# A change to a kernel

A Trainium2 kernel in raw Bass. Each change is traced through the code before it is run; then its result is given, and at the end why.

## The inputs

From the reference program:

~~~python
kernel_name = 'mk_gnn_resnorm_d2_gnn_r8_9f5202'
~~~

The reference program's inputs, by name, type and shape:

~~~text
x: float32 [6250, 128]
src: int32 [200000]
dst: int32 [200000]
edge_attr_128: float32 [200000, 128]
edge_weight: float32 [200000]
L0_gnn_W1: float32 [128, 128]
L0_gnn_b1: float32 [128]
L0_gnn_W2: float32 [128, 128]
L0_gnn_b2: float32 [128]
L0_gnn_W3: float32 [128, 128]
L0_gnn_b3: float32 [128]
L1_gnn_W1: float32 [128, 128]
L1_gnn_b1: float32 [128]
L1_gnn_W2: float32 [128, 128]
L1_gnn_b2: float32 [128]
L1_gnn_W3: float32 [128, 128]
L1_gnn_b3: float32 [128]
~~~

## The kernel

This version passes the check below. Parts that the changes do not touch are left out, as marked.

~~~python
import math
import numpy as np
import concourse.bass as bass
from concourse import mybir
from contextlib import ExitStack
F32 = mybir.dt.float32
BF16 = mybir.dt.bfloat16
F32R = mybir.dt.float32r
I32 = mybir.dt.int32
ALU = mybir.AluOpType
ACT = mybir.ActivationFunctionType
P = 128
N = 6250
E = 200000
D = 128
NT = -(-N // P)
# ... lines 17 to 19 left out
BLK = P * C4
NB = -(-E // BLK)
EP = NB * BLK
CT = -(-(EP // P) // P)
GS = 10
IS = 7 * GS
IH = NT * IS
SB = 490
BLOCKS = 16
S = BLOCKS * SB
ITS = S // IS
ST = -(-S // P)
SP_ = ST * P
PARTS = 2
NG7 = 7
RING = 7
WIDE = 2
NEAR = 4
NEARC = NEAR * IS
# ... lines 39 to 45 stand in the diff
EPS = 1e-5
DELTA = CUTOFF / (D - 1)
COEFF = -0.5 / (DELTA * DELTA)
EPP = EP // P
KT = -(-EPP // P)
KR = EPP - (KT - 1) * P
KL = E - (P - 1) * EPP
PAIRS = -(-NB // 2)
PBLK = 2 * BLK
width = lambda f: BLK * min(2, NB - 2 * f)
HGRP = 4
groups = [(a, min(a + HGRP, NT)) for a in range(0, NT, HGRP)]
NG = len(groups)
assert 0 < KL < EPP and KL % C4 == 0 and KT % 4 == 1
assert CH + N - 1 <= S and BLOCKS * SB == ITS * IS and NT == NG7 * NG7
# ... lines 61 to 67 stand in the diff
    h_d = scratch("h_rows", (S, D), F32)
    x1_d = scratch("x1_rows", (NP, D), F32)
    run_d = scratch("running_products", (EP + 1, D), F32)
    ONES_ROW = EP
    ef_whole = bass.AP(edge_attr.tensor, 0, [[EPP * D, P], [D, KL], [1, D]])
    ef_most = bass.AP(edge_attr.tensor, 0, [[EPP * D, P - 1], [D, EPP], [1, D]])
    outer = ExitStack()
    with outer:
# ... lines 76 to 79 left out
        def psem(name):
            prep_sems.append(nc.alloc_semaphore(name=name))
            return prep_sems[-1]
# ... lines 83 to 85 left out
        edge_src = sb("edge_src", [P, NB, C4], I32)
        edge_same = sb("edge_same", [P, NB, C4])
        edge_first = sb("edge_first", [P, NB, C4])
        last_row = sb("last_row", [P, NT], I32)
        last_i = sb("last_i", [P, NT], I32)
# ... lines 91 to 95 left out
        fd_i = sb("fd_i", [P, CT], I32)
        part_same, part_new, part_one = sb("part_same", [P, 1]), sb("part_new", [P, 1]), sb("part_one", [P, 1])
        e_row = sb("e_row", [P, 1], I32)
        e_next = sb("e_next", [P, 1], I32)
        s_fd = psem("s_first_in")
# ... lines 101 to 105 left out
        gran = sb_in(shared)("gran", [P, RING, 7, SB], BF16)
# ... lines 107 to 109 left out
        AHEAD = RING - 2
# ... lines 111 to 114 left out
        src_k = edge_src[:].rearrange("p b c -> p (b c)")
        same_k = edge_same[:].rearrange("p b c -> p (b c)")
        first_k = edge_first[:].rearrange("p b c -> p (b c)")
        def load_edges(sp, tile, flat, signal):
            sp.dma_start(tile[0:112], flat[0:112 * EPP].rearrange("(p k) -> p k", k=EPP)).then_inc(signal, 16)
            sp.dma_start(tile[112:P - 1], flat[112 * EPP:(P - 1) * EPP].rearrange("(p k) -> p k", k=EPP)
                         ).then_inc(signal, 16)
            sp.dma_start(tile[P - 1:P, 0:KL], flat[(P - 1) * EPP:E].rearrange("(a k) -> a k", a=1)
                         ).then_inc(signal, 16)
        with ExitStack() as ph:
            sbt = sb_in(ph)
            pcol_i = sbt("pcol_i", [P, 1], I32)
            ones_row = sbt("ones_row", [1, D])
# ... lines 128 to 134 stand in the diff
            rep_lo = sbt("rep_lo", [P, P, GS], BF16)
            rep_hi = sbt("rep_hi", [P, NT + 1], BF16)
            lo_t = sbt("lo_t", [P, SP_], BF16)
            hi_t = sbt("hi_t", [P, SP_, 2], BF16)
# ... lines 139 to 154 stand in the diff
            strict = sbt("strict", [ST, ST])
            chunk_no = sbt("chunk_no", [P, CT], I32)
            fd_parts = sbt("fd_parts", [P, 4, CT], I32)
            fd_f = sbt("fd_f", [P, 4, CT])
            marks = sbt("marks", [P, W2])
            chunk_i = sbt("chunk_i", [P, ST], I32)
            step_w = sbt("step_w", [P, ST])
            cnt = sbt("cnt", [P, ST])
# ... lines 163 to 169 left out
            SPLIT = (0, 1, 4, 8, 12, 16, 20, 24, 28)
            GROUPS = len(SPLIT) - 1
            LASTG = GROUPS - 1
            RB = [-(-c * 4 * IS // P) for c in SPLIT]
            assert RB[GROUPS] <= ST and max(b - a for a, b in zip(RB, RB[1:])) <= RTILES
            RB[GROUPS] = ST
            lo_all = lo_hot[:].rearrange("p r g i s -> p (r g i s)")
# ... lines 177 to 184 stand in the diff
                "p (j k) -> p j k", k=P)
            iota_i = hi_all[:, 4 * EPP:4 * EPP + 2 * P].bitcast(I32)
            number_i = hi_all[:, 4 * EPP + 2 * P:4 * EPP + 2 * (P + ST)].bitcast(I32)
            flat = lo_all
            first_hots = []
            for n, at in ((P, 0), (NT, P), (P, P + NT), (ST, 2 * P + NT)):
# ... lines 191 to 193 left out
            for j in range(GROUPS):
                for tab in range(2):
                    for a in range(RB[j], RB[j + 1], 4):
                        fills.append((j, tab, a, min(a + 4, RB[j + 1])))
            fills_to = [sum(1 for f in fills if f[0] <= j) for j in range(GROUPS)]
            s_num, s_oh, s_marks, s_msb, s_pre = (psem(n) for n in (
                "s_numbers", "s_first_hots", "s_marks", "s_marks_copied", "s_prefix"))
            s_chunk, s_link2, s_hots, s_sum, s_zero = (psem(n) for n in (
# ... lines 202 to 214 stand in the diff
            with nc.Block() as block:
                @block.sync
                def _(sp):
                    sp.wait_ge(s_pads, 1)
                    firsts = dst[0:(E // P) * P].rearrange("(c e) -> c e", e=P)[:, 0:1]
                    starts = dst[EPP:(P - 1) * EPP].rearrange("(p k) -> p k", k=EPP)[:, 0:1]
                    whole = (EP // P) // P
# ... lines 222 to 227 left out
                            "(a b) -> a b", a=1)).then_inc(s_fd, 16)
                    load_edges(sp, e_dst, dst, s_dst)
                    load_edges(sp, src_k, src, s_src)
                    with nc.allow_non_contiguous_dma(reason="first dst of every partition"):
                        sp.dma_start(e_next[0:112], starts[0:112]).then_inc(s_next, 16)
                        sp.dma_start(e_next[112:P - 2], starts[112:P - 2]).then_inc(s_next, 16)
# ... lines 234 to 241 stand in the diff
                    sp.dma_start(wt_d[0:(KT - 1) * P * P].rearrange("(j k p) -> k j p", k=P, p=P), wt_t[:, 0:KT - 1, :]
                                 ).then_inc(s_prep, 16)
                    sp.dma_start(wt_d[(KT - 1) * P * P:EP].rearrange("(k p) -> k p", p=P), wt_t[0:KR, KT - 1, :]
                                 ).then_inc(s_prep, 16)
                    p_tiles = p_d.rearrange("g p i c -> p i g c")
                    sp.wait_ge(s_xpad, 1)
# ... lines 248 to 260 left out
                    sp.wait_ge(s_tf, len(fills))
                    for i in range(24, 28):
                        for u in range(4):
# ... lines 264 to 268 left out
                            if odd and g < AHEAD:
# ... lines 270 to 276 left out
                    sp.wait_ge(s_prep, 16 * 3)
                    sp.wait_ge(s_next, 48)
                    sp.wait_ge(s_xin, 16 * 5)
                @block.gpsimd
                def _(pool):
                    nc.gpsimd.memset(ones_row[:], 1.0)
                    nc.gpsimd.iota(iota_i, [[1, P]], base=0, channel_multiplier=0)
# ... lines 284 to 297 stand in the diff
                def _(dve):
                    links = [0]
                    def link(ins):
                        links[0] += 1
                        ins.then_inc(s_link2, 1)
                        dve.wait_ge(s_link2, links[0])
                    nc.vector.memset(fd_i[:], PADNODE)
                    nc.vector.memset(e_dst[96:P, KL:EPP], PADNODE)
                    nc.vector.memset(src_k[96:P, KL:EPP], PADNODE)
                    nc.vector.memset(e_wt[96:P, KL:EPP], 0.0)
# ... lines 308 to 311 left out
                    nc.vector.memset(ones_f[:], 1.0)
# ... lines 313 to 317 left out
                    link(nc.vector.tensor_copy(pcol[:], pcol_i[:]))
                    link(nc.vector.tensor_scalar(ident[:], iota_f[:], pcol[:, 0:1], None, ALU.is_equal))
                    nc.vector.tensor_copy(ident_b[:], ident[:]).then_inc(s_const, 1)
                    nc.vector.tensor_scalar(neg_tri[:], iota_f[:], pcol[:, 0:1], -1.0, ALU.is_lt, ALU.mult)
                    dve.wait_ge(s_num, 1)
                    nc.vector.tensor_copy(number[:], number_i)
                    dve.wait_ge(s_fd, 48)
                    link(nc.vector.memset(fd_i[0:1, 0:1], PADNODE))
                    nc.vector.tensor_scalar(fd_parts[:, 0, :], fd_i[:], P - 1, None, ALU.bitwise_and)
                    nc.vector.tensor_scalar(fd_parts[:, 1, :], fd_i[:], 7, None, ALU.arith_shift_right)
                    link(nc.vector.tensor_tensor(chunk_no[:], chunk_no[:], fd_i[:], ALU.add))
                    nc.vector.tensor_scalar(fd_parts[:, 2, :], chunk_no[:], P - 1, None, ALU.bitwise_and)
                    link(nc.vector.tensor_scalar(fd_parts[:, 3, :], chunk_no[:], 7, None, ALU.arith_shift_right))
                    link(nc.vector.tensor_copy(fd_f[:], fd_parts[:]))
                    for i, n in enumerate((P, NT, P, ST)):
                        hot = first_hots[i]
                        last = nc.vector.tensor_tensor(hot, fd_f[:, i, :].unsqueeze(2).to_broadcast([P, CT, n]),
# ... lines 335 to 343 stand in the diff
                    dve.wait_ge(s_pre, 1)
                    nc.vector.tensor_tensor_scan(before[:, 0:NT], ones_f[:, 0:NT], banks[3][:, 0:NT], 0.0,
                                                 ALU.mult, ALU.add)
                    link(nc.vector.tensor_tensor_scan(before[:, NT:W2], ones_f[:, 0:ST], banks[3][:, NT:W2], 0.0,
                                                      ALU.mult, ALU.add))
                    link(nc.vector.tensor_tensor(upto[:], before[:], banks[2][:, 0:W2], ALU.add))
                    nc.vector.tensor_copy(chunk_i[:], upto[:, NT:W2]).then_inc(s_chunk, 1)
                    nc.vector.tensor_tensor(step_w[:], number[:], upto[:, NT:W2], ALU.subtract)
                    nc.vector.tensor_tensor(last_i[:], number[:, 0:NT], upto[:, 0:NT], ALU.add)
                    nc.vector.memset(stage[:, 1], 0.0).then_inc(s_zero, 1)
                    nc.vector.tensor_copy(rep_lo[:], iota_f[:].unsqueeze(2).to_broadcast([P, P, GS]))
                    nc.vector.tensor_scalar(rep_hi[:], iota_f[:, 0:NT + 1], 1.0, None, ALU.add)
                    nc.vector.tensor_scalar(strict[:], iota_f[0:ST, 0:ST], pcol[0:ST, 0:1], None, ALU.is_gt)
                    def hots(i, u):
                        r, at = u % 2, bass.ds(i * (4 * IS) + u * IS, IS)
                        lo_of = lo_t[:, at].rearrange("p (g s) -> p g s", g=7)
                        nc.vector.tensor_tensor(lo_hot[:, r], lo_of.unsqueeze(2).to_broadcast([P, 7, P, GS]),
                                                rep_lo[:].unsqueeze(1).to_broadcast([P, 7, P, GS]), ALU.is_equal)
                        pairs_of = (NT + 1) // 2
                        nc.vector.tensor_tensor(hi_hot[:, r].rearrange("p s (h a) -> p s h a", a=2),
                                                hi_t[:, at, :].unsqueeze(2).to_broadcast([P, IS, pairs_of, 2]),
                                                rep_hi[:].rearrange("p (h a) -> p h a", a=2).unsqueeze(1).to_broadcast(
                                                    [P, IS, pairs_of, 2]), ALU.is_equal).then_inc(s_hots, 1)
                    dve.sem_inc(s_fill, 14)
                    def read_rows(j):
                        a, b = RB[j], RB[j + 1]
                        n = b - a
# ... lines 371 to 392 stand in the diff
                        nc.vector.tensor_copy(kc[:], banks[4][0:ST, 0:2 * P].rearrange("r (a c) -> r a c", a=2)
                                              ).then_inc(s_kc, 1)
                        dve.wait_ge(s_kc, 1)
                        nc.vector.tensor_tensor_scan(seg_sum[:], kc[:, 0, :], kc[:, 1, :], 0.0, ALU.mult, ALU.add)
                        nc.vector.tensor_tensor_scan(kept[:], kc[:, 0, :], zeros_r[:], 1.0, ALU.mult, ALU.add)
                        nc.vector.tensor_tensor_scan(row_sum[:], ones_f[0:ST, :], kc[:, 1, :], 0.0, ALU.mult, ALU.add
                                                     ).then_inc(s_seg, 1)
                    def carries():
                        dve.wait_ge(s_tl, 1)
                        nc.vector.tensor_copy(carry_c[:, 0:1], banks[6][0:ST, 0:1])
                        link(nc.vector.tensor_copy(tails[:], banks[5][0:1, 0:2 * ST].rearrange("o (a r) -> o a r", a=2)))
                        nc.vector.tensor_tensor_scan(carry_r[0:1, 1:ST + 1], tails[0:1, 1, :], tails[0:1, 0, :], 0.0,
                                                     ALU.mult, ALU.add).then_inc(s_car, 1)
                    dve.wait_ge(s_te, fills_to[0])
# ... lines 407 to 411 left out
                    for j in range(1, GROUPS):
                        dve.wait_ge(s_te, fills_to[j])
# ... lines 414 to 427 left out
                    link(nc.vector.tensor_copy(carry_c[:, 1:2], banks[6][0:ST, 8:9]))
                    nc.vector.tensor_scalar(pair[:, :, 0], row_sum[:], carry_c[:, 0:1], None, ALU.add)
                    nc.vector.scalar_tensor_tensor(pair[:, :, 1], kept[:], carry_c[:, 1:2], seg_sum[:], ALU.mult,
                                                   ALU.add).then_inc(s_pair, 1)
                    dve.wait_ge(s_pair, 1)
                    link(nc.vector.tensor_scalar(norm_s[:], pair[:, :, 1], 1.0, None, ALU.max))
                    nc.vector.reciprocal(norm_s[:], norm_s[:]).then_inc(s_ndr, 1)
                    dve.wait_ge(s_hist, 1)
                    link(nc.vector.tensor_reduce(norm_src[:], counts.rearrange("p (h s) -> p h s", s=GS),
                                                 mybir.AxisListType.X, ALU.add))
                    link(nc.vector.tensor_scalar(norm_src[:], norm_src[:], 1.0, None, ALU.max))
                    nc.vector.reciprocal(norm_src[:], norm_src[:]).then_inc(s_recip, 1)
                @block.scalar
# ... lines 441 to 451 stand in the diff
                            act.wait_ge(s_tf, f + 1)
                            turned, n = banks[4 + f % TBANKS][:, 0:(b - a) * P], (b - a) * P
                            if tab == 0:
                                nc.scalar.copy(lo_t[:, a * P:b * P], turned).then_inc(s_te, 1)
                            else:
# ... lines 457 to 462 stand in the diff
                        act.wait_ge(s_wtt, g + 1)
                        n = P if b < KT else KR
                        nc.scalar.copy(wt_t[0:n, a:b, :], banks[4 + g % 3][0:n, 0:(b - a) * P].rearrange(
                            "k (j p) -> k j p", p=P)).then_inc(s_wtc, 1)
                    act.wait_ge(s_wt, 48)
                    nc.scalar.activation(first_k, e_wt, ACT.Relu, bias=cutoff[:], scale=-1.0).then_inc(s_short, 1)
                    act.wait_ge(s_short, 1)
                    nc.scalar.activation(first_k, first_k, ACT.Sin, bias=half_pi[:], scale=math.pi / CUTOFF
                                         ).then_inc(s_sin, 1)
                    act.wait_ge(s_sin, 1)
                    nc.scalar.activation(first_k, first_k, ACT.Identity, bias=half[:], scale=0.5)
# ... lines 474 to 477 left out
                    def copy_counts(i, u):
                        act.wait_ge(s_pst[u % 2], i * 32 + 16 * (u // 2 + 1))
                        for g in range(7):
# ... lines 481 to 483 left out
                            nc.scalar.copy(stage[:, u % 2, :, g * GS:(g + 1) * GS],
                                           banks[f % 4][:, 0:GS * NT].rearrange("p (s h) -> p h s", h=NT)
# ... lines 486 to 502 left out
                def _(pe):
# ... lines 504 to 510 left out
                    nc.tensor.matmul(banks[2][:, 0:W2], neg_tri[:], marks[:], start=True, stop=True)
                    nc.tensor.matmul(banks[3][:, 0:W2], ones_f[:], marks[:], start=True, stop=True).then_inc(s_pre, 1)
                    pe.wait_ge(s_const, 1)
                    pe.wait_ge(s_wt, 48)
                    for g in range(-(-KT // 4)):
                        if g >= 3:
                            pe.wait_ge(s_wtc, g - 2)
# ... lines 518 to 520 left out
                                                       e_wt[:, j * P:j * P + n], ident[:])
                        last.then_inc(s_wtt, 1)
                    def add_counts(r, g):
                        return nc.tensor.matmul(counts, ident_b[:], stage[:, r, :, g * GS:(g + 1) * GS],
                                                start=False, stop=False)
                    pe.sem_inc(s_sum, 7)
                    pe.wait_ge(s_zero, 1)
# ... lines 528 to 534 stand in the diff
                            _, tab, a, b = fills[f]
                            if f >= TBANKS:
# ... lines 537 to 543 stand in the diff
                    def turn_counts():
                        pe.wait_ge(s_cnt, 1)
                        pe.wait_ge(s_te, len(fills))
                        nc.tensor.transpose(banks[4][0:ST, 0:P], marks[:, NT:W2], ident[:])
                        nc.tensor.transpose(banks[4][0:ST, P:2 * P], cnt[:], ident[:]).then_inc(s_kt, 1)
                    def ends_of_rows():
                        pe.wait_ge(s_seg, 1)
# ... lines 551 to 554 left out
                    pe.wait_ge(s_wtc, -(-KT // 4))
                    turn_tables(0)
                    def count_steps(i, u):
                        pe.wait_ge(s_hots, i * 4 + (u + 1))
                        for g in range(7):
                            f = u * 7 + g
                            pe.wait_ge(s_ev, i * 28 + (f + 1))
                            for s in range(GS):
                                last = nc.tensor.matmul(banks[f % 4][:, s * NT:(s + 1) * NT], lo_hot[:, u % 2, g, :, s],
                                                        hi_hot[:, u % 2, g * GS + s, 0:NT], start=True, stop=True)
# ... lines 565 to 582 left out
                    nc.tensor.matmul(banks[6][0:ST, 8:9], carry_r[0:1, 0:ST], ones_f[0:1, 0:1], start=True, stop=True
# ... lines 584 to 587 left out
                    nc.tensor.matmul(counts, zero_b[:], stage[:, 1, :, 0:GS], start=False, stop=True).then_inc(s_hist, 1)
        nc.clear_and_free_semaphores(prep_sems)
        nc.all_engine_barrier()
        with ExitStack() as ph:
# ... lines 592 to 594 left out
            wide = sbt("wide", [P, WIDE, 7, SB], F32R)
            by_tile = lambda ring, i, a, b: ring[:, i % RING, :, a * IS:b * IS].rearrange("p i (t s) -> p t i s", s=IS)
            in_runs = lambda i, a, b: wide[:, i % WIDE, a:b, 0:SB].rearrange("p t (i s) -> p t i s", s=IS)
            x_again = sbt("x_again", [P, 2, 7, D])
            kn = sbt("kn", [P, 2, 2, SB])
            seg = sbt("seg", [P, 2, SB])
            scaled = sbt("scaled", [P, SB])
# ... lines 602 to 610 left out
            edge_part = x_again[:].rearrange("p r t d -> p (r t d)")[:, 0:EPP]
            edge_ints = edge_part.bitcast(I32)
# ... lines 613 to 631 left out
            h_rows = h_d.rearrange("(b r) d -> b r d", r=SB)
            x1_rows = x1_d.rearrange("(t p) d -> p t d", p=P)
            def blocks_for(t):
                return min(BLOCKS, -(-(P * t + P - 1 + CH + 1) // SB))
            LATE = next(t for t in range(NT) if blocks_for(t) == BLOCKS)
            assert NT - 7 < LATE < NT
            PARTS_AT = {7: 0, 8: 1, 10: 2, 12: 3, 14: 4}
            assert all(blocks_for(7 * q + 6) <= b - 1 for b, q in PARTS_AT.items())
# ... lines 640 to 646 left out
            class At:
# ... lines 648 to 651 left out
                def parity(self):
                    assert self.step % 2 == 0
                    return self.const % 2
                def ring(self, n):
                    assert self.step % n == 0
# ... lines 657 to 659 left out
                def value(self, mul=1, add=0):
                    c = self.const * mul + add
# ... lines 662 to 671 left out
            with nc.Block() as block:
                @block.sync
                def _(sp):
# ... lines 675 to 696 left out
                    def load_kn(n, b):
                        r = n.parity()
                        sp.dma_start(kn[:, r], kn_rows[:, :, bass.ds(b.value(SB), SB)]).then_inc(s_kn[r], 16)
                    for r in range(2):
                        sp.wait_ge(s_pst[r], 16 * (ITS // 2 + 1))
                    for i in range(AHEAD, RING):
# ... lines 703 to 711 left out
                    for tile, row in zip(b_all, (b1, b2, b3)):
                        sp.dma_start(tile[:], row.rearrange("(a d) -> a d", a=1).to_broadcast([P, D])).then_inc(s_w, 16)
# ... lines 714 to 732 left out
                def _(pool):
                    pool.wait_ge(s_sml, 16 * 3)
                    for t in range(NT):
                        pool.indirect_dma_start(out=pairs[:, t, :], out_offset=None, in_=pair_d,
# ... lines 737 to 739 left out
                    nc.gpsimd.iota(edge_ints, [[1, EPP]], base=0, channel_multiplier=0).then_inc(s_eno, 1)
                    for k in range(1, 4):
                        pool.wait_ge(s_hp, NG7 * k)
                        for t in range(NT):
                            stored = blocks_for(t)
                            if t == 0 or stored != blocks_for(t - 1):
                                for r in range(2):
                                    mine = (BLOCKS * (k - 1) + stored + 1 - r) // 2
                                    pool.wait_ge(s_hst[r], 32 * (mine + 1))
                            pool.indirect_dma_start(out=x_sb[:, t, :], out_offset=None, in_=h_d[0:stored * SB, :],
# ... lines 750 to 752 left out
                def _(act):
                    def copy_h(k, m):
# ... lines 755 to 757 left out
                        nc.scalar.activation(h_out[:, r].rearrange("p t d -> p (t d)"), rbanks[r][:],
                                             ACT.Relu if k < 2 else ACT.Identity).then_inc(s_ho, 1)
                    def store_h(m, b):
# ... lines 761 to 765 left out
                        act.dma_start(of_block[:, 3 * P:SB, :].rearrange("o p d -> (o p) d"),
                                      h_out[4 * P - SB:P, r, 3, :]).then_inc(s_hst[r], 16)
                    def widen(i):
                        if i < 3 * BLOCKS * NG7:
# ... lines 770 to 772 left out
                            nc.scalar.copy(in_runs(i, NEAR, 7), by_tile(gran, i, NEAR, 7)).then_inc(s_wf, 1)
                    def part(k, q):
# ... lines 775 to 777 left out
                        nc.scalar.copy(hps[:, 7 * q:7 * q + 7, 0, :], x_sb[:, 7 * q:7 * q + 7, :]).then_inc(s_p1, 1)
# ... lines 779 to 831 left out
                def _(pe):
                    def granule(k, n, g, i=None):
                        if g == 0:
                            pe.wait_ge(s_scan, n.value(1, 1))
                        y, r = ybanks[n.parity()][:, 0:SB], (n.parity() + g) % WIDE if i is None else i % WIDE
# ... lines 837 to 848 left out
                    def times_w(k, m):
                        pe.wait_ge(s_scaled, m.value(1, 1))
                        pe.wait_ge(s_ho, m.value(1, 1))
                        rows = rbanks[m.parity()]
                        for t, a in enumerate((0, P, 2 * P, SB - P)):
                            last = nc.tensor.matmul(rows[:, t * D:(t + 1) * D], scaled[:, a:a + P], ws[k][:],
# ... lines 855 to 885 left out
                def _(dve):
                    links = [0]
                    def link(ins):
                        links[0] += 1
                        ins.then_inc(s_link3, 1)
                        dve.wait_ge(s_link3, links[0])
                    def post(m, granules=7):
# ... lines 893 to 895 left out
                        nc.vector.tensor_tensor_scan(seg[:, r, :], kn[:, r, 0, :], ybanks[r][:, 0:SB],
                                                     seg[:, 1 - r, SB - 1:SB], ALU.mult, ALU.add).then_inc(s_scan, 1)
                        dve.wait_ge(s_scan, m.value(1, 3))
                        dve.wait_ge(s_z, m.value(1, 1))
                        nc.vector.tensor_tensor(scaled[:], seg[:, r, :], kn[:, r, 1, :], ALU.mult).then_inc(s_scaled, 1)
                    def bias_rows(k, m):
                        dve.wait_ge(s_z, m.value(1, 2))
                        rows = rbanks[m.parity()][:].rearrange("p (t d) -> p t d", d=D)
                        nc.vector.tensor_tensor(rows, rows, b_all[k][:].unsqueeze(1).to_broadcast([P, 4, D]), ALU.add
                                                ).then_inc(s_zrow, 1)
                    def clear_carry(k):
                        if k:
                            dve.wait_ge(s_scaled, BLOCKS * k)
                        nc.vector.memset(seg[:, 1, SB - 1:SB], 0.0).then_inc(s_carry0, 1)
                        dve.wait_ge(s_carry0, k + 1)
                    def scale_h(k, q):
# ... lines 912 to 914 left out
                        nc.vector.tensor_tensor(part, part, norm_src[:, 7 * q:7 * q + 7].unsqueeze(2).to_broadcast([P, 7, D]),
                                                ALU.mult).then_inc(s_hm, 1)
# ... lines 917 to 922 left out
                    def rest_h(k, q):
                        dve.wait_ge(s_p1, NG7 * k + q + 1)
                        nc.vector.tensor_tensor(hps[:, 7 * q:7 * q + 7, 1, :], x_sb[:, 7 * q:7 * q + 7, :],
                                                hps_f[:, 7 * q:7 * q + 7, 0, :], ALU.subtract).then_inc(s_hp, 1)
                    def last_rows():
                        dve.wait_ge(s_pairs, 16 * NT)
                        link(nc.vector.tensor_scalar(has_f[:], pairs[:, :, 1], 0.0, None, ALU.is_gt))
                        nc.vector.tensor_scalar(alt_f[:], has_f[:], float(-ONES_ROW), float(ONES_ROW), ALU.mult, ALU.add)
                        link(nc.vector.scalar_tensor_tensor(has_f[:], pairs[:, :, 0], -1.0, has_f[:], ALU.add, ALU.mult))
                        nc.vector.tensor_tensor(last_row[:], has_f[:], alt_f[:], ALU.add)
                    def edge_work(n, g):
                        if (n, g) == (4, 4):
                            nc.vector.memset(edge_ints[96:P, KL:EPP], PADNODE).then_inc(s_epad, 1)
                        elif (n, g) == (5, 2):
                            dve.wait_ge(s_edge, 48)
                            nc.vector.memset(same_k[:, 0:1], 0.0)
                            nc.vector.tensor_tensor(same_k[:, 1:EPP], edge_ints[:, 1:EPP], edge_ints[:, 0:EPP - 1],
                                                    ALU.is_equal).then_inc(s_esame, 1)
                            nc.vector.tensor_tensor(goes_on[:], e_next[:], edge_ints[:, EPP - 1:EPP], ALU.is_equal
# ... lines 942 to 945 left out
                        elif (n, g) == (5, 5):
                            dve.wait_ge(s_esame, 3)
                            nc.vector.scalar_tensor_tensor(edge_part[:, 1:EPP], same_k[:, 1:EPP], float(2 * 2048),
                                                           edge_part[:, 1:EPP], ALU.mult, ALU.add).then_inc(s_esame, 1)
                        elif (n, g) == (5, 6):
                            dve.wait_ge(s_esame, 4)
                            nc.vector.tensor_reduce(first_new[:], edge_part[:, 1:EPP], mybir.AxisListType.X, ALU.min
                                                    ).then_inc(s_esame, 1)
                        elif (n, g) == (6, 2):
                            dve.wait_ge(s_esame, 5)
                            nc.vector.memset(edge_part[96:P, KL:EPP], 0.0).then_inc(s_epad, 1)
                            nc.vector.tensor_scalar(all_same[:], first_new[:], float(2 * 2048), None, ALU.is_ge)
                            link(nc.vector.tensor_scalar(at_row[:], first_new[:], float(EPP), -1.0, ALU.min, ALU.add))
                            nc.vector.scalar_tensor_tensor(e_row[:], pcol[:], float(EPP), at_row[:], ALU.mult, ALU.add)
                            link(nc.vector.tensor_tensor(part_same[:], all_same[:], goes_on[:], ALU.mult))
                            nc.vector.tensor_tensor(part_new[:], goes_on[:], part_same[:], ALU.subtract)
                            nc.vector.tensor_scalar(part_one[:], goes_on[:], -1.0, 1.0, ALU.mult, ALU.add)
                        elif (n, g) == (6, 3):
                            nc.vector.tensor_scalar(src_k, src_k, float(N - 1), None, ALU.min)
                        elif (n, g) == (9, 3):
                            dve.wait_ge(s_edge, 96)
                            nc.vector.scalar_tensor_tensor(first_k, edge_part, CUTOFF, first_k, ALU.is_lt, ALU.mult
                                                           ).then_inc(s_esame, 1)
                        elif (n, g) == (9, 4):
                            dve.wait_ge(s_esame, 6)
                            nc.vector.tensor_tensor(same_k, same_k, first_k, ALU.mult).then_inc(s_esame, 1)
                        elif (n, g) == (9, 5):
                            dve.wait_ge(s_esame, 7)
                            nc.vector.tensor_tensor(first_k, first_k, same_k, ALU.subtract).then_inc(s_esame, 1)
                    nc.vector.memset(halves[:], 0.5)
                    nc.vector.memset(soft_max[:], SOFT_MAX)
                    nc.vector.tensor_scalar(center[:], pcol[:], -DELTA, None, ALU.mult).then_inc(s_cst, 1)
                    dve.sem_inc(s_scan, 2)
                    def first_bias():
                        dve.wait_ge(s_v, 16 * 4)
                        nc.vector.tensor_scalar(c1_over[:], c1_sb[:], -SOFT_MAX, None, ALU.add)
                        link(nc.vector.tensor_scalar(c1_turned[:], c1_sb[:], -1.0, SOFT_MAX, ALU.mult, ALU.add))
                    def layer_norm(i):
# ... lines 984 to 987 left out
                        nc.vector.tensor_tensor(x_sb[:, a:b, :], x_sb[:, a:b, :], x_again[:, q % 2, a - 7 * q:b - 7 * q],
                                                ALU.add).then_inc(s_ln, 1)
# ... lines 990 to 999 left out
                    def reciprocals(i):
                        a, b = CUTS[i], CUTS[i + 1]
                        dve.wait_ge(s_bn, 2 * NORMS_TO[i])
                        link(nc.vector.tensor_scalar(rstd[:, a:b], mom[:, a:b, 1], EPS, None, ALU.add))
                        nc.vector.reciprocal(rstd[:, a:b], rstd[:, a:b]).then_inc(s_rv, 1)
                    def normalise(i):
                        a, b = STORES[i]
                        dve.wait_ge(s_sd, 1 + (a >= 35) + (a >= LATE))
                        for t in range(a, b):
                            last = nc.vector.tensor_scalar(x_sb[:, t, :], x_sb[:, t, :], mom[:, t, 0:1], rstd[:, t:t + 1],
                                                           ALU.subtract, ALU.mult)
# ... lines 1011 to 1077 left out
        with ExitStack() as ph:
# ... lines 1079 to 1114 left out
            run_rows = run_d[0:EP, :].rearrange("(p k) d -> p k d", k=EPP)
# ... lines 1116 to 1118 left out
            with nc.Block() as block:
# ... lines 1120 to 1156 left out
                def _(pool):
                    for f in range(PAIRS):
                        if f >= U:
                            pool.wait_ge(s_v, f - U + 1)
                        for c in range(width(f) // P):
                            pool.indirect_dma_start(out=hgat[:, f % U, c, :], out_offset=None, in_=x1_d,
# ... lines 1163 to 1167 left out
                    pool.indirect_dma_start(out=fixed[:], out_offset=None, in_=run_d,
# ... lines 1169 to 1171 left out
                    pool.indirect_dma_start(out=run_d, out_offset=bass.IndirectOffsetOnAxis(ap=e_row[:, 0:1], axis=0),
# ... lines 1173 to 1175 left out
                def _(act):
                    def square(f):
                        if f < PAIRS:
                            part = dist[:, f % Q, 0:width(f)]
                            act.wait_ge(s_di[f % Q], 16 * (f // Q + 1))
                            nc.scalar.activation(part, part, ACT.Square, bias=center[:]).then_inc(s_sq4, 1)
# ... lines 1182 to 1186 left out
                    def rest1(f):
                        if f < PAIRS:
# ... lines 1189 to 1192 left out
                            nc.scalar.activation(excess[:, f % R, 0:n], ps1[:, 0:n], ACT.Relu, bias=c1_over[:]
                                                 ).then_inc(s_x14, 1)
                            nc.scalar.activation(a1[:, f % R, 0:n], ps1[:, 0:n], ACT.Relu, bias=c1_turned[:], scale=-1.0
                                                 ).then_inc(s_r1, 1)
                    def exp1(f):
                        if f < PAIRS:
                            l = a1[:, f % R, 0:width(f)]
                            act.wait_ge(s_r1, f + 1)
                            nc.scalar.activation(l, l, ACT.Exp, bias=soft_max[:], scale=-1.0).then_inc(s_e14, 1)
                    def log1(f):
                        if f < PAIRS:
                            l = a1[:, f % R, 0:width(f)]
                            act.wait_ge(s_e14, f + 1)
                            nc.scalar.activation(l, l, ACT.Ln, bias=halves[:], scale=0.5).then_inc(s_l14, 1)
                    def rest2(f):
                        if 0 <= f < PAIRS:
# ... lines 1209 to 1212 left out
                            nc.scalar.activation(a2[:, f % V, 0:n], ps2[f % 2][:, 0:n], ACT.Relu, bias=soft_max[:],
                                                 scale=-1.0).then_inc(s_r2, 1)
                    def exp2(f):
                        if 0 <= f < PAIRS:
                            l = a2[:, f % V, 0:width(f)]
                            act.wait_ge(s_r2, f + 1)
                            nc.scalar.activation(l, l, ACT.Exp, bias=soft_max[:], scale=-1.0).then_inc(s_e24, 1)
                    def log2(f):
                        if 0 <= f < PAIRS:
                            l = a2[:, f % V, 0:width(f)]
                            act.wait_ge(s_e24, f + 1)
                            nc.scalar.activation(l, l, ACT.Ln, bias=halves[:], scale=0.5).then_inc(s_l24, 1)
# ... lines 1225 to 1282 left out
                def _(dve):
                    links = [0]
                    def link(ins):
                        links[0] += 1
                        ins.then_inc(s_link4, 1)
                        dve.wait_ge(s_link4, links[0])
                    def larger(f):
                        if f < PAIRS:
                            z = ps2[f % 2][:, 0:width(f)]
                            dve.wait_ge(s_l24, f + 1)
                            nc.vector.scalar_tensor_tensor(z, z, -LN2, a2[:, f % V, 0:width(f)], ALU.add, ALU.max
                                                           ).then_inc(s_g4, 1)
                    def times_ef(f):
                        if f < PAIRS:
# ... lines 1297 to 1299 left out
                            nc.vector.tensor_tensor(z, z, ef4[:, f % Q, 0:width(f)], ALU.mult).then_inc(s_fin, 1)
                    def products(f):
                        if f < PAIRS:
# ... lines 1303 to 1307 left out
                            nc.vector.tensor_tensor(prod_e[:, f % R, 0:n], hgat[:, f % U, 0:n],
                                                    ps2[f % 2][:, 0:n * D].rearrange("p (c d) -> p c d", d=D), ALU.mult
                                                    ).then_inc(s_v, 1)
                    def run_on(b):
                        if b < NB:
# ... lines 1313 to 1319 left out
                            for c in range(C4):
# ... lines 1321 to 1324 left out
                                nc.vector.tensor_scalar(factors[:, c], before, edge_same[:, b, c:c + 1],
                                                        edge_first[:, b, c:c + 1], ALU.mult, ALU.add).then_inc(s_fac, 1)
                                dve.wait_ge(s_fac, C4 * b + c + 1)
                                nc.vector.tensor_tensor(rows_e[:, r, e, :], factors[:, c], prod_e[:, f % R, e, :], ALU.mult
# ... lines 1329 to 1332 left out
                    link(nc.vector.tensor_copy(c2_hi[:], c2_all[0:96, :]))
                    link(nc.vector.tensor_tensor(c2_rest[:], c2_all[0:96, :], c2_hi[:], ALU.subtract))
# ... lines 1335 to 1352 left out
                    nc.vector.tensor_scalar(fa[:], last, part_same[:, 0:1], None, ALU.mult).then_inc(s_fab, 1)
# ... lines 1354 to 1363 left out
                    nc.vector.tensor_tensor(fixed[:], fixed[:], banks[7][:, 0:P], ALU.mult).then_inc(s_fx, 1)
        with ExitStack() as ph:
# ... lines 1366 to 1384 left out
            with nc.Block() as block:
# ... lines 1386 to 1425 left out
                def _(act):
                    def copy_turned(g):
# ... lines 1428 to 1431 left out
                        nc.scalar.copy(prodT[:, g % 2, 0:cols], banks[g % 2][:, 0:cols]).then_inc(s_ptc, 1)
# ... lines 1433 to 1443 left out
                    def root(g):
                        a, b = groups[g]
                        act.wait_ge(s_l5, 4 * g + 4)
                        nc.scalar.activation(rstd[:, a:b], mom[:, a:b, 1], ACT.Ln, bias=eps5[:]).then_inc(s_lv5, 1)
# ... lines 1448 to 1460 left out
                def _(dve):
                    def biased(g):
                        a, b = groups[g]
                        dve.wait_ge(s_z, g + 1)
                        nc.vector.tensor_tensor(zs[:, a:b, :], banks[2 + g % ZB][:, 0:(b - a) * D].rearrange(
                            "p (t d) -> p t d", d=D), c3_all[:, 0:b - a, :], ALU.add).then_inc(s_zs, 1)
                    def residual(g):
# ... lines 1468 to 1473 left out
                        nc.vector.tensor_tensor(x_sb[:, sl, :], x_sb[:, sl, :], soft[:, sl, :], ALU.add).then_inc(s_l5, 1)
# ... lines 1475 to 1517 left out
~~~

## The check

Each version is built for the chip and then run in the instruction-level simulator with its race detector on. The run must end, and the outputs must be finite and agree with the reference within bounds. A version can fail by a data race, a semaphore race, a deadlock, NaN or inf, wrong values, a read of memory that it has not written, or a refusal by the build. The simulator fills memory that was never written with NaN and refuses most reads of bytes that still belong to an earlier tile. The race detector takes semaphore waits and drains, with what follows from them, as order. Queue order serves between TensorE's matmuls and transposes, except in the row-tile case below; on another engine it does not order a compute instruction's write after an earlier compute instruction's read, whatever the distance. It also counts as data races, when nothing orders them, two engines on one PSUM bank and 32-partition quadrant, reads included; two matmuls from different row tiles of one tiling mode into one bank and quadrant; and two Pool instructions in which different Q7 cores both read or both write the same 16 partitions, the cores being counted from each operand's start partition. A wait on an engine's compute instruction covers its earlier compute instructions. Most reads of SBUF or PSUM bytes last written under another tensor's name are refused, padding included.

## Change 1, to the kernel above

~~~diff
--- before.py
+++ after.py
@@ -39,7 +39,6 @@
 FULL = E // BLK
 TAIL = E - FULL * BLK
 PADNODE = 8191
-SRCBITS = 13
 CUTOFF = 5.0
 LN2 = 0.6931471805599453
 SOFT_MAX = 18.0
@@ -61,7 +60,7 @@
 def gnn(nc, x, src, dst, edge_attr, edge_weight, w1, b1, w2, b2, w3, b3, v1, c1, v2, c2, v3, c3, out):
     scratch = lambda name, shape, dt: nc.dram_tensor(name, shape, dt, kind="Internal").ap()
     wt_d = scratch("weight_by_step", (EP,), F32)
-    pk_d = scratch("packed_edges", (EP,), I32)
+    rec_d = scratch("edge_records", (EP, 2), I32)
     kn_d = scratch("keep_and_norm_of_steps", (2, SP_), F32)
     pair_d = scratch("edges_up_to_and_in_degree", (SP_, 2), F32)
     p_d = scratch("step_counts", (NG7, P, ITS, SB), BF16)
@@ -128,7 +127,7 @@
             half_pi, cutoff, half = (sbt(n, [P, 1]) for n in ("minus_half_pi", "cutoff", "half"))
             s_pads, s_iota, s_const = psem("s_pads"), psem("s_iota"), psem("s_const")
             s_dst, s_src, s_next, s_wt = psem("s_dst_in"), psem("s_src_in"), psem("s_next_in"), psem("s_wt_in")
-            s_pk, s_prep, s_wtt, s_wtc = psem("s_packed"), psem("s_prep_stored"), psem("s_wt_turned"), psem("s_wt_copied")
+            s_hi, s_rec, s_prep, s_wtt, s_wtc = psem("s_src_high"), psem("s_records"), psem("s_prep_stored"), psem("s_wt_turned"), psem("s_wt_copied")
             s_short, s_sin, s_halves = psem("s_short_of_cutoff"), psem("s_sin"), psem("s_halves")
             lo_hot = sbt("lo_hot", [P, 2, 7, P, GS], BF16)
             hi_hot = sbt("hi_hot", [P, 2, IS, NT + 1], BF16)
@@ -139,16 +138,17 @@
             RTILES = 9
             slots = gran[:].rearrange("p r i c -> p (r i c)")
             stage = slots[:, AHEAD * 7 * SB:RING * 7 * SB].rearrange("p (u t s) -> p u t s", u=2, t=NT)
-            rows = slots[:, 0:4 * RTILES * P].bitcast(I32).rearrange("p (j t e) -> p j t e", j=2, t=RTILES)
-            ints = slots[:, 4 * RTILES * P:10 * RTILES * P].bitcast(I32).rearrange("p (a t e) -> p a t e", a=3, t=RTILES)
-            edge_d, lo_i, hi_i = ints[:, 0], ints[:, 1], ints[:, 2]
-            mine, lo_b, hi_b = (slots[:, n * RTILES * P:(n + 1) * RTILES * P].rearrange("p (t e) -> p t e", t=RTILES)
-                                for n in (10, 11, 12))
+            rows = slots[:, 0:8 * RTILES * P].bitcast(I32).rearrange("p (j t e) -> p j t e", j=2, t=RTILES)
+            rows_dst = rows.rearrange("p j t (e a) -> p j t e a", a=2)[:, :, :, :, 0]
+            rows_part = slots[:, 0:8 * RTILES * P].rearrange("p (j t e a) -> p j t e a", j=2, t=RTILES, a=4)
+            rows_lo, rows_hi = rows_part[:, :, :, :, 2], rows_part[:, :, :, :, 3]
+            mine, hi_b = (slots[:, n * RTILES * P:(n + 1) * RTILES * P].rearrange("p (t e) -> p t e", t=RTILES)
+                          for n in (8, 9))
             W2 = NT + ST
-            small = slots[:, 13 * RTILES * P:AHEAD * 7 * SB].bitcast(F32)
+            small = slots[:, 10 * RTILES * P:AHEAD * 7 * SB].bitcast(F32)
             neg_tri, number = small[:, 0:P], small[:, P:P + ST]
             before, upto = (small[:, P + ST + n * W2:P + ST + (n + 1) * W2] for n in range(2))
-            assert 13 * RTILES * P + 2 * (P + ST + 2 * W2) <= AHEAD * 7 * SB
+            assert 10 * RTILES * P + 2 * (P + ST + 2 * W2) <= AHEAD * 7 * SB
             ident_b = sbt("ident_b", [P, P], BF16)
             zero_b = sbt("zero_b", [P, P], BF16)
             ones_f = sbt("ones_f", [P, P])
@@ -177,8 +177,12 @@
             hi_all = hi_hot[:].rearrange("p r s h -> p (r s h)")
             FIRSTS = CT * (2 * P + NT + ST) + 1
             lent = lambda tile, start, n, dt: tile[:, start + 2 * EPP * n:start + 2 * EPP * (n + 1)].bitcast(dt)
-            assert FIRSTS <= 14 * P * GS
-            e_dst, e_pk = (lent(hi_all, 0, n, I32) for n in range(2))
+            assert FIRSTS % 2 == 0 and FIRSTS + 4 * EPP <= 14 * P * GS
+            e_dst, e_hi = (lent(lo_all, FIRSTS, n, I32) for n in range(2))
+            records = hi_all[:, 0:4 * EPP]
+            rec_dst = records.bitcast(I32).rearrange("p (k a) -> p k a", a=2)[:, :, 0]
+            rec_part = records.rearrange("p (k a) -> p k a", a=4)
+            rec_lo, rec_hi = rec_part[:, :, 2], rec_part[:, :, 3]
             assert RB[2] * P + 2 * EPP + 2 * KT * P <= SP_
             e_wt = lent(lo_t, RB[2] * P, 0, F32)
             wt_t = lo_t[:, RB[2] * P + 2 * EPP:RB[2] * P + 2 * EPP + 2 * KT * P].bitcast(F32).rearrange(
@@ -202,13 +206,12 @@
                 "s_chunk", "s_link2", "s_hots_ready", "s_counts_summed", "s_zeros"))
             s_hist, s_recip, s_xpad, s_xin = (psem(n) for n in ("s_hist", "s_recip", "s_x_padded", "s_x_in"))
             s_row = [psem(f"s_rows_in{j}") for j in range(GROUPS)]
-            s_lo, s_lob, s_hib, s_tf, s_te = (psem(n) for n in (
-                "s_lo_ready", "s_lo_cast", "s_hi_cast", "s_table_filled", "s_table_copied"))
+            s_hib, s_tf, s_te = (psem(n) for n in ("s_hi_masked", "s_table_filled", "s_table_copied"))
             s_fill, s_ev = psem("s_counts_filled"), psem("s_counts_copied")
             s_cnt, s_kt, s_kc, s_seg, s_tl, s_car, s_cc, s_ndr, s_nd, s_pair = (psem(n) for n in (
                 "s_cnt", "s_kc_turned", "s_kc_copied", "s_segments", "s_tails", "s_carry", "s_carry_col",
                 "s_norm_recip", "s_norm", "s_pairs"))
-            s_pks = psem("s_packed_stored")
+            s_recs = psem("s_records_stored")
             parts_of = lambda j: ((SPLIT[j], SPLIT[j] + 1), (SPLIT[j] + 1, SPLIT[j + 1])) if j < LASTG else (
                 (SPLIT[j], SPLIT[j] + 1), (SPLIT[j] + 1, SPLIT[j] + 3), (SPLIT[j] + 3, SPLIT[j + 1]))
             counts = banks[7][:, 0:GS * NT]
@@ -234,8 +237,8 @@
                         sp.dma_start(e_next[P - 2:P - 1], dst[(P - 1) * EPP:(P - 1) * EPP + 1].rearrange(
                             "(a b) -> a b", a=1)).then_inc(s_next, 16)
                     load_edges(sp, e_wt, edge_weight, s_wt)
-                    sp.wait_ge(s_pk, 1)
-                    sp.dma_start(pk_d.rearrange("(p k) -> p k", k=EPP), e_pk).then_inc(s_pks, 16)
+                    sp.wait_ge(s_rec, 2)
+                    sp.dma_start(rec_d.rearrange("(p k) a -> p (k a)", k=EPP), records.bitcast(I32)).then_inc(s_recs, 16)
                     sp.wait_ge(s_iota, 1)
                     sp.dma_start(run_d[ONES_ROW:ONES_ROW + 1, :], ones_row[:]).then_inc(s_prep, 16)
                     sp.wait_ge(s_wtc, -(-KT // 4))
@@ -284,14 +287,14 @@
                     nc.gpsimd.iota(pcol_i[:], [[1, 1]], base=0, channel_multiplier=1)
                     nc.gpsimd.iota(chunk_no[:], [[P, CT]], base=0, channel_multiplier=1).then_inc(s_iota, 1)
                     nc.gpsimd.iota(number_i, [[P, ST]], base=0, channel_multiplier=1).then_inc(s_num, 1)
-                    pk_rows = pk_d.rearrange("(c e) -> c e", e=P)
+                    rec_rows = rec_d.rearrange("(c e) a -> c (e a)", e=P)
                     pool.wait_ge(s_chunk, 1)
-                    pool.wait_ge(s_pks, 16)
+                    pool.wait_ge(s_recs, 16)
                     for j in range(GROUPS):
                         if j >= 2:
-                            pool.wait_ge(s_hib, j - 1)
+                            pool.wait_ge(s_tf, fills_to[j - 2])
                         for t in range(RB[j], RB[j + 1]):
-                            pool.indirect_dma_start(out=rows[:, j % 2, t - RB[j], :], out_offset=None, in_=pk_rows,
+                            pool.indirect_dma_start(out=rows[:, j % 2, t - RB[j], :], out_offset=None, in_=rec_rows,
                                                     in_offset=bass.IndirectOffsetOnAxis(ap=chunk_i[:, t:t + 1], axis=0)
                                                     ).then_inc(s_row[j], 16)
                 @block.vector
@@ -335,9 +338,11 @@
                                                        iota_f[:, 0:n].unsqueeze(1).to_broadcast([P, CT, n]), ALU.is_equal)
                     last.then_inc(s_oh, 1)
                     dve.wait_ge(s_dst, 48)
-                    link(nc.vector.tensor_scalar(e_pk, e_dst, SRCBITS, None, ALU.logical_shift_left))
+                    nc.vector.tensor_copy(rec_dst, e_dst)
                     dve.wait_ge(s_src, 48)
-                    nc.vector.tensor_tensor(e_pk, e_pk, src_k, ALU.bitwise_or).then_inc(s_pk, 1)
+                    nc.vector.tensor_scalar(e_hi, src_k, 7, None, ALU.arith_shift_right).then_inc(s_hi, 1)
+                    dve.wait_ge(s_hi, 1)
+                    nc.vector.scalar_tensor_tensor(rec_lo, e_hi, float(-P), src_k, ALU.mult, ALU.add).then_inc(s_rec, 1)
                     dve.wait_ge(s_marks, 1)
                     nc.vector.tensor_copy(marks[:, 0:NT], banks[0][:, 0:NT])
                     nc.vector.tensor_copy(marks[:, NT:W2], banks[1][:, 0:ST]).then_inc(s_msb, 1)
@@ -371,22 +376,15 @@
                         dve.wait_ge(s_row[j], 16 * n)
                         if j:
                             dve.wait_ge(s_tf, fills_to[j - 1])
-                            dve.wait_ge(s_lob, j)
-                        row = rows[:, j % 2, 0:n, :]
-                        link(nc.vector.tensor_scalar(edge_d[:, 0:n, :], row, SRCBITS, None,
-                                                     ALU.arith_shift_right))
                         for t in range(a, b):
-                            last = nc.vector.tensor_scalar(mine[:, t - a, :], edge_d[:, t - a, :], step_w[:, t:t + 1], 0.0,
-                                                           ALU.is_equal, ALU.add, accum_out=cnt[:, t:t + 1])
+                            last = nc.vector.tensor_scalar(mine[:, t - a, :], rows_dst[:, j % 2, t - a, :],
+                                                           step_w[:, t:t + 1], 0.0, ALU.is_equal, ALU.add,
+                                                           accum_out=cnt[:, t:t + 1])
                         link(last)
-                        nc.vector.tensor_scalar(lo_i[:, 0:n, :], row, P - 1, None, ALU.bitwise_and
-                                                ).then_inc(s_lo, 1)
-                        link(nc.vector.tensor_scalar(hi_i[:, 0:n, :], row, 7, 63, ALU.arith_shift_right,
-                                                     ALU.bitwise_and))
-                        nc.vector.scalar_tensor_tensor(hi_b[:, 0:n, :], hi_i[:, 0:n, :], 1.0, mine[:, 0:n, :],
-                                                       ALU.add, ALU.mult).then_inc(s_hib, 1)
+                        nc.vector.tensor_tensor(hi_b[:, 0:n, :], rows_hi[:, j % 2, 0:n, :], mine[:, 0:n, :], ALU.mult
+                                                ).then_inc(s_hib, 1)
                     read_rows(0)
-                    dve.wait_ge(s_pks, 16)
+                    dve.wait_ge(s_recs, 16)
                     dve.wait_ge(s_prep, 16 * 3)
                     def count_sums():
                         dve.wait_ge(s_kt, 1)
@@ -441,11 +439,6 @@
                 def _(act):
                     done = [0]
                     def tables(j):
-                        n = RB[j + 1] - RB[j]
-                        act.wait_ge(s_lo, j + 1)
-                        if j:
-                            act.wait_ge(s_tf, fills_to[j - 1])
-                        nc.scalar.copy(lo_b[:, 0:n, :], lo_i[:, 0:n, :]).then_inc(s_lob, 1)
                         while done[0] < fills_to[j]:
                             f = done[0]
                             _, tab, a, b = fills[f]
@@ -457,6 +450,8 @@
                                 nc.scalar.copy(hi_t[:, a * P:b * P, :], turned.unsqueeze(2).to_broadcast([P, n, 2])
                                                ).then_inc(s_te, 1)
                             done[0] += 1
+                    act.wait_ge(s_hi, 1)
+                    nc.scalar.activation(rec_hi, e_hi, ACT.Identity, bias=ones_f[:, 0:1]).then_inc(s_rec, 1)
                     act.wait_ge(s_halves, 1)
                     for g in range(-(-KT // 4)):
                         a, b = 4 * g, min(4 * g + 4, KT)
@@ -528,7 +523,6 @@
                     nc.tensor.matmul(counts, zero_b[:], stage[:, 1, :, 0:GS], start=True, stop=False)
                     done = [0]
                     def turn_tables(j):
-                        pe.wait_ge(s_lob, j + 1)
                         pe.wait_ge(s_hib, j + 1)
                         while done[0] < fills_to[j]:
                             f = done[0]
@@ -537,7 +531,7 @@
                                 pe.wait_ge(s_te, f - TBANKS + 1)
                             for t in range(a, b):
                                 last = nc.tensor.matmul(banks[4 + f % TBANKS][:, (t - a) * P:(t - a + 1) * P],
-                                                        (lo_b, hi_b)[tab][:, t - RB[j], :], ident_b[:],
+                                                        (rows_lo[:, j % 2], hi_b)[tab][:, t - RB[j], :], ident_b[:],
                                                         start=True, stop=True)
                             last.then_inc(s_tf, 1)
                             done[0] += 1
~~~

### Trace

1. Hunks in order.
   - `SRCBITS` goes.
   - DRAM `pk_d` (EP,) becomes `rec_d` (EP, 2).
   - Semaphore `s_pk` gives way to `s_hi` and `s_rec`.
   - In `gran`, `rows` doubles to 256 ints per tile. `edge_d`, `lo_i`, `hi_i` and `lo_b` go, `mine` and `hi_b` become pieces 8 and 9, and `small` starts at piece 10.
   - `e_dst` and the new `e_hi` lie in `lo_hot`, and `records` lies in `hi_hot`.
   - `s_lo` and `s_lob` go, and `s_pks` becomes `s_recs`.
   - Sync stores `records` after `s_rec` 2.
   - Pool gathers 256-int rows, with `s_tf` in place of `s_hib`.
   - DVE builds `rec_dst`, `e_hi` and `rec_lo`, and `read_rows` shrinks.
   - ACT loses the `lo_b` copy and gains `rec_hi`.
   - PE drops the `s_lob` wait and reads `rows_lo` from the gathered rows.

2. Numbers. `C4`'s line is left out; 4 fits the 512-column banks and both asserts on `KL` and `KT`. Then BLK=512, NB=391, EP=200192, EPP=1564, KT=13, KL=1372, CT=13, ST=62. RB = 0, 3, 9, 18, 27, 35, 44, 53, 62, so a group has at most 9 tiles.

3. Layout in `gran`. RTILES*P=1152. `rows` takes 9216 bf16 = 4608 ints = 2·9·256. `rows_dst` is [P,2,9,128]. `rows_part` has 9216/(2·9·4)=128 entries of four halves: halves 0-1 are dst, 2 lo and 3 hi. `mine` is 9216..10368, `hi_b` is 10368..11520, and `small` needs 824 more, ending at 12344 of 17150. Nothing overlaps, and `stage` starts at 17150.

4. Layout in `lo_hot` and `hi_hot`. FIRSTS=13·367+1=4772, which is even, so the int32 view starts at byte 9544, a multiple of 4. 4772+6256=11028 ≤ 17920. The first hots end at about 4771, below `e_dst`; their slicing line is left out. `records` fills 0..6256 of `hi_all`, and `iota_i` still starts at 6256, with the numbers ending at 6636 of 7000.

5. Are all bytes of `records` written before the store? `tensor_copy(rec_dst, e_dst)` writes every dst word, pads included. `rec_lo` and `rec_hi` write halves 2 and 3 of all 1564 entries. `s_rec` gets 1 from `rec_lo` and 1 from `rec_hi`, and `sp.wait_ge(s_rec, 2)` needs both, so neither increment can stand in for the other. The `rec_dst` copy is earlier on DVE than `rec_lo`, so the wait covers it.

6. Do `rec_lo` on DVE and `rec_hi` on ACT race? Nothing orders them. Their offsets are 4k+2 and 4k+3 bf16, two bytes each, so no byte is shared; only the spans interleave. `rec_dst` against `rec_hi` is ordered by `act.wait_ge(s_hi, 1)`.

7. Values. A src of 6249 gives hi 48 and lo 6249−6144=105; the record holds 105 and 49. A pad of 8191 gives hi 63, lo 127, stored 64. All are exact in bf16 and in the fp32 ALU. The old path made `(hi_i+1)*mine`; the new one is `rows_hi*mine` with the +1 already in, which is the same.

8. Operand legality. The shift is int32 to int32. The scalar_tensor_tensor mixes int32 inputs with an fp32 immediate and writes bf16 at a step of 4; the removed code also fed int32 `hi_i` to that instruction. The ACT Identity reads int32, as the removed `lo_b` copy did, with bias `ones_f[:, 0:1]`, memset on DVE before the `s_hi` instruction, so written and ordered. On PE the stationary `rows_lo` steps 4 elements along the free dimension; `lo_hot[..., s]` already steps 10. Partitions come from dim 0 only.

9. Does ACT's earlier wait on `s_hi` close a cycle? DVE reaches that instruction after `s_num`, `s_fd`, `s_dst` and `s_src`, which come from iotas and from loads issued ahead of the sync queue's `s_rec` wait. The weight copies that ACT now postpones are needed by sync's later `s_wtc` wait and by PE after its marks, neither of which feeds `s_hi` in the printed lines. `rec_hi` then completes `s_rec`, the store gives `s_recs`, and Pool starts. The chain is straight.

10. Reuse of `lo_hot`. `hots` overwrites `e_hi`, which ACT and DVE read. `dve.wait_ge(s_recs, 16)` follows `read_rows(0)`; that store was issued only after both `s_rec` increments, so both readers have finished. The same wait frees `records` in `hi_hot`. PE's reads of the first hots end before `s_marks`, which DVE has waited for.

11. Gather ring. Groups 0 and 1 go to halves 0 and 1 at once. For j=2 Pool waits `s_tf` ≥ fills_to[0]: RB 0..3 gives one fill per table, so 2. PE has then finished `rows_lo` of group 0, and since `turn_tables(0)` waited for `s_hib` 1, DVE has finished reading `rows_dst` and `rows_hi` too. At j=7 the wait is fills_to[5], which covers group 5 in half 1 likewise. The old `s_hib` wait would not have covered PE; the new one does.

12. Could this later gather deadlock? `read_rows(j)` waits for `s_row[j]` and then `s_tf` fills_to[j-1]. Pool's condition, fills_to[j-2], is weaker than what the same DVE call already needs. The DVE and PE interleaving is left out in part, but no stronger demand is added to it.

13. Removed waits. PE's `s_lob` guarded `lo_b`, now gone; `rows_lo` bytes are ordered by `s_row[j]` → DVE → `s_hib` j+1 → PE. DVE's `s_lob` guarded `lo_i`, also gone. `hi_b` reuse keeps `s_tf` fills_to[j-1], and `mine` reuse follows through PE's `s_hib` wait. `link(last)` orders `mine` before the product. ACT's writes over the lent part of `lo_t` (from column 1152, groups 2 on) still follow `s_prep` 48, because DVE waits for it before `read_rows(2)` can raise `s_hib`.

14. Later loads into `gran`: sync waits `s_tf` = len(fills), after which PE has left `rows_lo` and `hi_b`, and DVE's reads precede through `s_hib`. Most of the load lines are left out.

15. Store and gather shapes. `records.bitcast(I32)` is [128, 3128], matching `p (k a)`. `rec_rows` is [1564, 256], the old row count, into 256-int slots. Pool waits for the full 16.

16. Weighing: no fault was found. The riskiest new access is PE reading the gathered `rows_lo` while Pool refills the ring, closed by `pool.wait_ge(s_tf, fills_to[j - 2])`. A smaller doubt is the interleaved unordered writes of step 6, which share no byte. The forecast is a pass.

Verdict before the run: it passes the check (chance of passing: 86 in 100).

### Result

The version failed with a data race.

~~~text
RaceCondition: Single-core race (core 0)
READ(step_w) without proper synchronization with prior op WRITE(step_w) which is DVE instruction #39, but this READ is only synchronized with DVE instructions through #38.
Prior Instruction I-694 : DVE TensorTensor out=[dt.float32@step_w_set:[[62, 128], [1, 62]]] in=[dt.float32@gran_set+5888:[[12005, 128], [1, 62]], dt.float32@gran_set+6110:[[12005, 128], [1, 62]]] op=AluOpType.subtract 
Current Instruction I-702 : DVE TensorScalarPtr wait:S[s_rows_in0]>=48 out=[dt.bfloat16@gran_set+9216:[[24010, 128], [1, 128]], dt.float32@cnt_set:[[62, 128], [1, 1]]] in=[dt.int32@gran_set:[[12005, 128], [2, 128]], dt.float32@step_w_set:[[62, 128], [1, 1]], 0] op0=AluOpType.is_equal reverse0=False op1=AluOpType.add reverse1=False apply_transpose=False is_tensor_scalar_addr=False is_scalar_tensor_tensor=False is_tensor_tensor_scan=False negate_second_output=False 
~~~

## Trying a fix

The message names two DVE instructions. The prior one, I-694, writes `step_w`: its inputs at `gran_set` offsets 5888 and 6110 are `number` and `upto[:, NT:W2]` (5760+128, then +62+111+49). The current one, I-702, is the first `mine` compare of `read_rows(0)`, which reads `step_w` as its scalar. Its wait, `s_rows_in0` >= 48, covers three gathers; Pool issued them after `s_chunk`, so it reaches back only to the `chunk_i` copy just before #39. Queue order does not supply the rest. The old `edge_d` shift stood between them inside `link(...)`, which covered `step_w` too; the change deleted it. A repair needs a DVE wait that covers the write, or an explicit drain, before the first compare. Linking the `step_w` write states that dependency and covers every group; `rep_lo`, `strict` and the other neighbours still precede `link(last)`.

~~~diff
--- before.py
+++ after.py
@@ -354,5 +354,5 @@
                     link(nc.vector.tensor_tensor(upto[:], before[:], banks[2][:, 0:W2], ALU.add))
                     nc.vector.tensor_copy(chunk_i[:], upto[:, NT:W2]).then_inc(s_chunk, 1)
-                    nc.vector.tensor_tensor(step_w[:], number[:], upto[:, NT:W2], ALU.subtract)
+                    link(nc.vector.tensor_tensor(step_w[:], number[:], upto[:, NT:W2], ALU.subtract))
                     nc.vector.tensor_tensor(last_i[:], number[:, 0:NT], upto[:, 0:NT], ALU.add)
                     nc.vector.memset(stage[:, 1], 0.0).then_inc(s_zero, 1)
~~~

`link` raises `s_link2` when the `step_w` write completes and makes DVE wait for it, so the compares of all groups read it in order. The count stays consistent because `links[0]` numbers every link. No other engine's progress is needed, so no cycle can arise. The remaining risk is a second fault in later groups, hidden by this stop, such as reuse of `rows` or `mine`; the `s_tf` and `s_hib` waits appear to cover both. Chance of passing: 88 in 100.

The patched version passed the check.

The run confirms that waiting on the `step_w` write clears the reported race and that no second fault follows in this check; the patched version was not run on a chip. The patch cures the fault with a real wait. Another place is a `dve.wait_ge(s_zero, 1)` before `read_rows(0)`, if no left-out line raises `s_zero`.

## Why change 1 failed

The deciding rule: on DVE a read after a write needs a wait or an explicit drain, since, as the Trainium skill's VectorE page says, the DRAIN after each op does not make it safe. Before the change, the `s_link2` wait on the removed shift protected these lines, because a wait on an engine's compute instruction covers its earlier compute instructions.

That page also measured that one intervening DVE op removes the stale read. Five stand here (`last_i`, `stage` memset, `rep_lo`, `rep_hi`, `strict`), plus a wait on a gather. So probably only the checker objects; not run on a chip.

The trace in hindsight. Step 13 went wrong. It listed the removed waits as `s_lob` on PE and DVE, and never listed the wait inside the removed `link(...)` around the `edge_d` shift, though `link` is printed as `then_inc(s_link2, 1)` followed by `dve.wait_ge`. It then credited `link(last)` with ordering `mine`, without asking what orders the inputs of the instructions before it.

Walking DVE from `step_w` to the first compare of `read_rows(0)` would have shown that no wait on its own later work was left. Step 15 named only Pool's wait for the full 16 of `s_recs`, and no step followed Pool's wait for `s_chunk`.

The message bears out some counts of steps 2 and 3: ST=62, three tiles in group 0, and the starts of `mine` and `small`. The trace named no second fault, and the run of the patched version showed none.

To carry over. When a change deletes a wait, alone or together with the instruction it was wrapped around, list the earlier writes and reads which that wait covered, those of the waiting engine itself included. Then find, for each later access that conflicts with one of them, the wait that still covers it, counting where a cross-engine chain actually begins.
